# A change to a kernel

A Trainium2 kernel in raw Bass. Each change is traced through the code before it is run; then its result is given, and at the end why.

## The inputs

From the reference program:

~~~python
kernel_name = 'mk_gnn_resnorm_d2_gnn_r8_6564ee'
_drawn_inputs = setup_inputs
def setup_inputs(seed: int=0):
    np.random.seed(seed)
    _w = jnp.asarray
    def _rec_inputs():
        import jax
        import jax.numpy as jnp
        _gk = jax.random.key(seed)
        x = -0.000202 + 1 * jax.random.normal(jax.random.fold_in(_gk, 1), (12500, 256), jnp.float32)
        src = jax.random.randint(jax.random.fold_in(_gk, 2), (200000,), 0, 12500, jnp.int32)
        dst = jax.random.randint(jax.random.fold_in(_gk, 3), (200000,), 0, 12500, jnp.int32)
        _o = jnp.argsort(dst, stable=True)
        src = src[_o]
        dst = dst[_o]
        return (x, src, dst)
    x, src, dst = _rec_inputs()
    def _L0_gnn_setup():
        import jax, jax.numpy as jnp
        import numpy as np
        N_NODES = 3125
        N_EDGES = 50000
        D = 256
        key = jax.random.key(seed)
        k1, k2, k3, k4, k5 = jax.random.split(key, 5)
        feat = jax.random.normal(k1, (N_NODES, D), dtype=jnp.float32)
        src = jax.random.randint(k2, (N_EDGES,), 0, N_NODES, dtype=jnp.int32)
        dst = jax.random.randint(k3, (N_EDGES,), 0, N_NODES, dtype=jnp.int32)
        a = float(np.sqrt(6.0 / (D + D)))
        W1 = jax.random.uniform(k4, (D, D), minval=-a, maxval=a, dtype=jnp.float32)
        W2 = jax.random.uniform(k5, (D, D), minval=-a, maxval=a, dtype=jnp.float32)
        b = jnp.zeros((D,), dtype=jnp.float32)
        return {'feat': feat, 'W1': W1, 'W2': W2, 'b': b, 'src': src, 'dst': dst}
    _L0_gnn_all = _L0_gnn_setup()
    _L0_gnn_in = {k: v for k, v in _L0_gnn_all.items() if k in ('W1', 'W2', 'b')}
    del _L0_gnn_all
    def _L1_gnn_setup():
        import jax, jax.numpy as jnp
        import numpy as np
        N_NODES = 12500
        N_EDGES = 200000
        IN_DIM = 256
        OUT_DIM = 256
        key = jax.random.key(seed)
        k1, k2, k3 = jax.random.split(key, 3)
        x = jax.random.normal(k1, (N_NODES, IN_DIM), dtype=jnp.float32)
        limit = 0.1 * np.sqrt(6.0 / (IN_DIM + OUT_DIM))
        W = jax.random.uniform(k2, (OUT_DIM, IN_DIM), dtype=jnp.float32, minval=-limit, maxval=limit)
        b = jnp.zeros((OUT_DIM,), dtype=jnp.float32)
        edge_index = jax.random.randint(k3, (2, N_EDGES), 0, N_NODES, dtype=jnp.int64)
        return {'x': x, 'W': W, 'b': b, 'edge_index': edge_index}
    _L1_gnn_all = _L1_gnn_setup()
    _L1_gnn_in = {k: v for k, v in _L1_gnn_all.items() if k in ('W', 'b')}
    del _L1_gnn_all
    return {'x': x, 'src': src, 'dst': dst, 'L0_gnn_W1': _L0_gnn_in['W1'], 'L0_gnn_W2': _L0_gnn_in['W2'], 'L0_gnn_b': _L0_gnn_in['b'], 'L1_gnn_W': _L1_gnn_in['W'], 'L1_gnn_b': _L1_gnn_in['b']}
def setup_inputs(seed=0):
    import zlib
    import numpy as np
    out = dict(_drawn_inputs(seed))
    spreads = {'L0_gnn_b': (0.0, 0.8), 'L1_gnn_b': (0.0, 0.1)}
    factors = {'L0_gnn_W2': 3.893}
    for name, (base, spread) in spreads.items():
        noise = np.random.default_rng([zlib.crc32(name.encode()), seed]).standard_normal(out[name].shape)
        drawn = base * np.exp(spread * noise) if base else spread * noise
        out[name] = jnp.asarray(drawn.astype(out[name].dtype))
    for name, factor in factors.items():
        out[name] = (out[name] * factor).astype(out[name].dtype)
    return out
~~~

## The kernel

This version passes the check below. Parts that the changes do not touch are left out, as marked.

~~~python
import concourse.bass as bass
from concourse import mybir
from contextlib import ExitStack
F32, BF16, I32, U8 = mybir.dt.float32, mybir.dt.bfloat16, mybir.dt.int32, mybir.dt.uint8
ALU = mybir.AluOpType
ACT = mybir.ActivationFunctionType
AX = mybir.AxisListType
P = 128
D = 256
KF = D // P
NODES = 12500
EDGES = 200000
NW = -(-NODES // P)
NPAD = NW * P
LAST_ROWS = NODES - (NW - 1) * P
ROUNDS = NW // 2
U = 32
TILES = ROUNDS * U
GT = 8
GR = U // GT
GROUPS = TILES // GT
DW = D + 1
PITCH = 264
ACC_W = NW + 1
BLOCKS = -(-TILES // P)
FULL_TILES = EDGES // P
LAST_EDGES = EDGES - FULL_TILES * P
LAST_BLOCK_TILES = TILES - (BLOCKS - 1) * P
# ... lines 29 to 34 left out
SRC_BATCHES = (TILES - STEP_TILES) // HB
HI = NW
GPB = P // GT
LAST_K = 1
# ... lines 39 to 43 left out
ENDS = ROUNDS - 1
AHEAD = 3
HOTS = 4
SUMS = 4
QT = U // 4
FINAL = -(-EDGES // P) - (ROUNDS - 1) * U
X_CHUNKS = [(w, w + 7) for w in range(0, NW, 7)]
KEPT = 6
KEPT_ROUNDS = ROUNDS - 2
KEPT_TILES = KEPT * KEPT_ROUNDS
UNIT = 3
KEPT_UNITS = KEPT_TILES // UNIT
UNITS = U * PITCH // (UNIT * D)
# ... lines 57 to 59 left out
KE = KEPT * P
DUMP = NPAD
LOOP_FIRST = 2
HANDS = (ROUNDS - 3) // 2
# ... lines 64 to 70 stand in the diff
    table = [nc.dram_tensor("scaled_x", (NPAD, D), F32, kind="Internal").ap(),
             nc.dram_tensor("x1", (NPAD, D), F32, kind="Internal").ap()]
    kept = nc.dram_tensor("kept_rows", (KEPT_ROUNDS, P, KEPT * D), F32, kind="Internal").ap()
    row_bytes = nc.dram_tensor("hand_row_bytes", (ROUNDS - 1, P), I32, kind="Internal").ap()
    base_dram = nc.dram_tensor("group_bases", (BLOCKS * GPB,), I32, kind="Internal").ap()
    sums_dram = [nc.dram_tensor(f"sums{n}", (NPAD + P, DW), F32, kind="Internal").ap() for n in range(2)]
    with ExitStack() as ctx:
        def sb(name, shape, dt=F32):
            return ctx.enter_context(nc.sbuf_tensor(name, shape, dt))
        def sem(name):
            return ctx.enter_context(nc.semaphore(name))
        big = sb("big", [P, ACC_W * DW])
        acc = big[:, :].rearrange("p (w f) -> p w f", w=ACC_W)
        x_all = big[:, 0:NW * D].rearrange("p (w f) -> p w f", w=NW)
        ring = sb("ring", [P, U, PITCH])
        ring_flat = ring[:, :, :].rearrange("p u f -> p (u f)")
        early = [ring_flat[:, n * UNIT * D:(n + 1) * UNIT * D] for n in range(UNITS)]
        staging = big[:, NAT_AT:NW * D]
# ... lines 89 to 95 stand in the diff
        src_hi = sb("src_hi", [P, TILES], BF16)
        place_hot = dst_col[:, 0:KE]
        place_src = dst_col[:, KE:2 * KE].bitcast(I32)
        hot_space = sb("hot_space", [P, HOTS, GT, P])
# ... lines 100 to 102 left out
        digit_t = hot_space[:, :, :, :].rearrange("p b t n -> p (b t n)")[:, 0:TILES].bitcast(I32)
        lo_hot = [hot[:, n, :, 0:P] for n in range(2)]
        hi_hot = [hot[:, n, :, P:P + HI] for n in range(2)]
        steps = dst_rel[:, :].bitcast(BF16)[:, 0:2 * SB * (P + HI)].rearrange("p (n t j) -> p n t j", n=2, t=SB)
# ... lines 107 to 113 stand in the diff
        ones = sb("ones", [P, P])
        zeros = sb("zeros", [P, DW])
        dump_row = sb("dump_row", [P, 1])
        lane = sb("lane", [P, 1])
# ... lines 118 to 121 left out
        floor_i = sb("floor_i", [BLOCKS, GPB], I32)
        floor_late = sb("floor_late", [BLOCKS, GPB // GR, GR - LAST_K - 1], I32)
        floor_f = sb("floor_f", [BLOCKS, GPB])
        gmin_i = sb("gmin_i", [BLOCKS, GPB], I32)
        bad = sb("bad", [BLOCKS, 4])
        flag = sb("flag", [1, 1], I32)
        base_row = sb("base_row", [1, BLOCKS * GPB], I32)
        block_row = sb("block_row", [1, BLOCKS * GPB], I32)
# ... lines 130 to 132 left out
        r_kept = sb("r_kept", [P, KEPT * (KEPT_ROUNDS + 1)])
# ... lines 134 to 136 left out
        hand_src = [columns[0:1, :].bitcast(I32), between[0:1, :].bitcast(I32)]
# ... lines 138 to 145 left out
        sums_space = sb("sums_space", [P, KEPT * NW])
        sums_t = sums_space[:, 0:2 * DW].rearrange("p (s f) -> p s f", s=2)
        block_hot = sums_space[:, :].rearrange("p (b t n) -> p b t n", b=2, t=UNIT)
        hand_sources = x_t[0][0:ROUNDS - 1, 0:P].bitcast(I32)
# ... lines 150 to 155 left out
        scal = sb("scal", [P, 8])
        pair = [scal[:, 2 * n:2 * n + 2] for n in range(4)]
        stats = sb("stats", [P, 2, 6])
# ... lines 159 to 215 left out
        idx_ready = sem("idx_ready")
        rows_in = [sem(f"rows_in{u}") for u in range(U)]
        gather_turn = sem("gather_turn")
# ... lines 219 to 223 left out
        groups_done = sem("groups_done")
        groups_added = sem("groups_added")
        act_turn = sem("act_turn")
# ... lines 227 to 246 left out
        one_idx_ready = sem("one_idx_ready")
        row_in = sem("row_in")
        row_added = sem("row_added")
        tile_over = sem("tile_over")
        sums_zeroed = sem("sums_zeroed")
        block = ctx.enter_context(nc.Block())
        def group_no(layer, i, k):
# ... lines 254 to 259 stand in the diff
            return layer * FEW + h
        def one_row(layer, start):
            return table[layer].bitcast(U8).rearrange("n (a b) -> a (n b)", a=1)[:, bass.ds(start, ROW_BYTES)]
        @block.sync
        def _(sp):
            for s in range(2):
                sp.sem_inc(stored[s], 16)
            sp.dma_start(first_src[:, :], src[U * P:U * P + KE].rearrange("(t p) -> p t", p=P),
                         allow_slow_non_contiguous=True).then_inc(sources_in, 16)
            sp.dma_start(hand_sources, src[0:(ROUNDS - 1) * U * P].rearrange("(i t e) -> i t e", t=U, e=P)[:, HAND_U, :]
# ... lines 270 to 280 left out
            def load_x_chunk(first, end):
                if end * D > NAT_AT:
                    sp.wait_ge(x_padded, 1)
                whole = min(end, NW - 1)
                sp.dma_start(x_all[:, first:whole, :],
                             x[first * P:whole * P, :].rearrange("(w p) f -> p w f", p=P)).then_inc(x_loaded, 16)
                if end == NW:
# ... lines 288 to 300 left out
            def store_kept(n):
                place, half = n % UNITS, n % (KEPT // UNIT)
                sp.wait_ge(early_in[place], 16 * UNIT * (n // UNITS + 1))
                sp.dma_start(kept[n * UNIT // KEPT, :, half * UNIT * D:(half + 1) * UNIT * D],
# ... lines 305 to 315 left out
            def load_x(layer, m, w, s):
# ... lines 317 to 321 left out
                else:
                    sp.dma_start(x_t[s][:, :], x[bass.ds(w * P, P), :]).then_inc(x_in[s], 16)
            def store(layer, m, w, s):
                sp.wait_ge(out_ready[s], node_no(layer, m) + 1)
                if layer == 0:
                    sp.dma_start(table[1][bass.ds(w * P, P), :], out_t[s][:, :]).then_inc(stored[s], 16)
                elif isinstance(w, int) and w == NW - 1:
                    sp.dma_start(out[w * P:NODES, :], out_t[s][0:LAST_ROWS, :]).then_inc(stored[s], 16)
                else:
                    sp.dma_start(out[bass.ds(w * P, P), :], out_t[s][:, :]).then_inc(stored[s], 16)
            def load_x_last(layer):
                first = (NW - 2) * P
# ... lines 334 to 336 left out
                sp.dma_start(x_last[0], rows[first:first + P, :]).then_inc(x_in[0], 16)
                sp.dma_start(x_last[1][0:LAST_ROWS, :], rows[first + P:NODES, :]).then_inc(x_in[1], 16)
# ... lines 339 to 351 left out
            def layer_end(layer):
                for s in range(2):
                    sp.wait_ge(stored[s], 16 * ((layer + 1) * ROUNDS + 1))
                if layer == 0:
                    sp.sem_inc(table1_whole, 1)
            def sum_rows(layer, s, w):
                sp.dma_start(sums_t[:, s, :], sums_dram[layer][bass.ds(w * P, P), :]).then_inc(sums_in, 16)
            def load_kept(i):
                sp.wait_ge(groups_done, group_no(0, i - 1, 0) + 1)
                sp.dma_start(ring[:, 0:KEPT, 0:D], kept[bass.ds(i - 1, 1), :, :].rearrange(
                    "a p (t f) -> p (a t) f", t=KEPT)).then_inc(kept_in, 16)
# ... lines 363 to 367 left out
            def load_hand_src(layer, h):
                sp.dma_start(hand_src[0], row_bytes[bass.ds(2 * h, 1), :]).then_inc(hand_src_in[0], 16)
            def hand_part(layer, h, part, load_next=False):
                if part == 0:
                    sp.wait_ge(hand_src_in[0], 16 * hand_no(layer, h))
                    sp.sem_inc(sync_turn, 1)
                first = part * HAND_ROWS
# ... lines 375 to 383 left out
            def pass_hand(layer, h):
                sp.wait_ge(hand_in[0][layer], 16 * P * h)
                sp.sem_inc(sync_turn, 1)
                sp.wait_ge(groups_done, group_no(layer, 2 * h - 1, GR - 1) + 1)
                sp.dma_start(ring[:, HAND_U, 0:D], hand_rows[0].bitcast(F32)).then_inc(hand_over[0], 16)
            def hand_free(layer, h):
                sp.wait_ge(hand_over[0], 16 * hand_no(layer, h))
                sp.sem_inc(sync_turn, 1)
# ... lines 392 to 436 left out
            with sp.Else():
                sp.wait_ge(acc_zeroed, 1)
                for n in range(2):
                    sp.dma_start(sums_dram[n][0:NPAD, :].rearrange("(p w) f -> p (w f)", p=P),
                                 big[:, 0:NW * DW]).then_inc(sums_zeroed, 16)
                    sp.dma_start(sums_dram[n][NPAD:NPAD + P, :], zeros[:, :]).then_inc(sums_zeroed, 16)
                for layer in range(2):
                    sp.wait_ge(tile_over, (layer + 1) * TILES + 1)
# ... lines 445 to 448 left out
                    with sp.Fori(0, ROUNDS - 2) as m:
# ... lines 450 to 452 left out
                    next_pair(layer, ROUNDS - 2)
                    for s in range(2):
                        sum_rows(layer, s, NW - 2 + s)
                    for s in range(2):
                        store(layer, ROUNDS - 1, NW - 2 + s, s)
                    layer_end(layer)
        @block.gpsimd
        def _(g):
            nc.gpsimd.iota(lane[:, :], pattern=[[0, 1]], base=0, channel_multiplier=1,
                           allow_small_or_imprecise_dtypes=True).then_inc(consts_made, 1)
            nc.gpsimd.iota(floor_i[:, :], pattern=[[2 * P, GPB // GR], [0, GR]], base=-2 * P,
                           channel_multiplier=2 * P * (GPB // GR)).then_inc(consts_made, 1)
            nc.gpsimd.iota(floor_late[:, :, :], pattern=[[2 * P, GPB // GR], [0, GR - LAST_K - 1]], base=0,
                           channel_multiplier=2 * P * (GPB // GR)).then_inc(consts_made, 1)
# ... lines 467 to 478 left out
                                    pattern=[[-1, P]], channel_multiplier=1).then_inc(consts_made, 1)
            nc.gpsimd.affine_select(out=lower[:, :], in_=lower[:, :], compare_op=ALU.is_gt, fill=0.0, base=0,
                                    pattern=[[-1, P]], channel_multiplier=1).then_inc(consts_made, 1)
            for n, (value, offset) in enumerate(((0.25, 0), (-0.25, 1), (0.25, 1 - P))):
# ... lines 483 to 494 stand in the diff
                    g.wait_ge(kept_out[place], 16 * (n // (UNITS * UNIT)))
                tile = (n // KEPT + 1) * U + n % KEPT
                sources = first_src[:, n:n + 1] if n < KEPT else src_col[:, tile:tile + 1]
                g.indirect_dma_start(early[place][:, t * D:(t + 1) * D], None, x,
                                     bass.IndirectOffsetOnAxis(ap=sources, axis=0)).then_inc(early_in[place], 16)
            g.wait_ge(sources_in, 32)
            for n in range(KEPT):
                gather_kept(n)
            g.wait_ge(edges_in_cols, 1)
            for n in range(KEPT, KEPT_TILES):
# ... lines 505 to 511 stand in the diff
            disordered = g.value_load(flag[0:1, 0:1], min_val=0, max_val=1)
            with g.If(disordered == 0):
# ... lines 514 to 536 stand in the diff
                for layer in range(2):
                    if layer == 1:
                        g.wait_ge(table1_whole, 1)
                    with g.Fori(0, TILES) as t:
# ... lines 541 to 551 stand in the diff
        @block.scalar
        def _(act):
            for n in range(2):
                act.wait_ge(edges_turned, 1 + n)
                cols = banks[:, 4 * n:4 * n + 4, :].rearrange("p a b -> p (a b)")[:, 0:TILES]
# ... lines 557 to 564 stand in the diff
                for t in range(tiles):
                    for digit, (first, size) in enumerate(((0, P), (P, HI))):
                        last = nc.scalar.activation(steps[:, half, t, first:first + size], columns[:, 0:size], ACT.Sign,
                                                    bias=step_digits[:, digit, bass.ds(n * SB + t, 1)], scale=-1.0)
                last.then_inc(steps_made, 1)
            act.wait_ge(step_digits_made, 1)
            with act.Fori(0, STEP_BATCHES // 2) as b:
# ... lines 572 to 578 left out
            for first, end in X_CHUNKS:
                for w in range(end - (end - first) * 2 // 5, end):
                    last = nc.scalar.activation(x_all[:, w, :], x_all[:, w, :], ACT.Copy, scale=r[:, w:w + 1])
                last.then_inc(x_scaled_act, 1)
            for c, (first, end) in enumerate(X_CHUNKS):
                act.wait_ge(x_scaled, c + 1)
                act.sem_inc(act_turn, 1)
                nc.scalar.dma_start(table[0][first * P:end * P, :].rearrange("(w p) f -> p w f", p=P),
                                    x_all[:, first:end, :]).then_inc(table_stored[c], 16)
            act.wait_ge(w_turned, 1)
            nc.scalar.copy(wt_s[:, :, :], banks[:, 0, :].rearrange("p (k o) -> p k o", k=KF)).then_inc(w_copied, 1)
            for c, (first, end) in enumerate(X_CHUNKS):
                if c % 2 == 1:
                    act.wait_ge(table_stored[c], 16)
# ... lines 593 to 603 stand in the diff
                nc.scalar.copy(acc[:, bass.ds(2 * m, 2), :],
                               zeros[:, :].unsqueeze(1).to_broadcast([P, 2, DW])).then_inc(acc_zeroed, 1)
            def take_sums(m, sums):
                act.sem_inc(act_turn, 1)
                nc.scalar.copy(halves[:, :, 0, :], sums[:, :, 0:D]).then_inc(sums_taken, 1)
            def take_turned(layer, m):
                parts = 2 if layer == 0 else 1
                for s in range(2):
                    act.wait_ge(halves_turned, 2 * node_no(layer, m) + s + 1)
                    if s == 0:
                        act.wait_ge(projected, 2 * node_no(layer, m) + 2)
                    act.sem_inc(act_turn, 1)
                    nc.scalar.copy(a_t[s][:, 0:parts, :, :].rearrange("p h k n -> p (h k n)"),
                                   turned[s][:, 0:parts * D]).then_inc(a_ready[s], 1)
            def roots(layer, m):
                if layer == 0:
                    act.wait_ge(square_ready, m + 1)
                    nc.scalar.activation(pair[2], pair[1], ACT.Sqrt).then_inc(norm_ready, 1)
                act.wait_ge(var_ready, node_no(layer, m) + 1)
                nc.scalar.activation(pair[3], mv[:, :, 1], ACT.Sqrt, bias=epsilon[:, 0:1]).then_inc(var_rooted, 1)
            def load_hand_src(layer, h):
                i = 2 * h + 1 if layer else SPAN * h + 1
                nc.scalar.dma_start(hand_src[1], row_bytes[bass.ds(i, 1), :]).then_inc(hand_src_in[1], 16)
            def load_starts(layer, h, part, load_next):
                first = part * HAND_ROWS
                _, starts = nc.values_load_multi_w_load_instructions(
                    hand_src[1][:, first:first + HAND_ROWS], engines=[mybir.EngineType.Activation], min_val=0,
                    max_val=(NODES - 1) * ROW_BYTES,
                    skip_runtime_bounds_check_because="a source is a node's number, as for the gathers")
# ... lines 633 to 641 stand in the diff
                first, end = ACT_BLOCKS[layer][block]
                for n in range(first, end):
                    place = first_row + n
                    nc.scalar.dma_start(hand_rows[1][place:place + 1, :].bitcast(U8),
                                        one_row(layer, starts[n % HAND_ROWS])).then_inc(hand_in[1][layer], 16)
            def pass_hand(layer, h):
                act.wait_ge(hand_in[1][layer], 16 * P * h)
                act.sem_inc(act_turn, 1)
# ... lines 650 to 686 stand in the diff
                for c in range(len(X_CHUNKS)):
                    act.wait_ge(table_stored[c], 16)
                act.wait_ge(ints_stored, 32)
                act.sem_inc(act_turn, 1)
                for layer in range(2):
                    if layer == 1:
# ... lines 693 to 719 stand in the diff
                    take_turned(layer, ENDS)
                    roots(layer, ENDS - 1)
                    if layer == 0:
                        for m in range(ENDS - 1, ROUNDS):
                            clear_sums(m)
                    roots(layer, ENDS)
            with act.Else():
                for layer in range(2):
# ... lines 728 to 734 stand in the diff
                            take_sums(m, sums_t)
                        take_turned(layer, m)
                        roots(layer, m)
        @block.vector
        def _(v):
            def ordered():
                v.drain()
            def hot_batch(n, batch, half):
                v.wait_ge(hot_used, n + 1)
                for digit, hots, size in ((src_lo, lo_hot, P), (src_hi, hi_hot, HI)):
                    vals = digit[:, bass.ds(batch * HB, HB)]
                    last = nc.vector.tensor_tensor(hots[half], lane_row[:, 0:size].unsqueeze(1).to_broadcast([P, HB, size]),
                                                   vals.unsqueeze(2).to_broadcast([P, HB, size]), ALU.is_equal)
                last.then_inc(hot_made, 1)
            v.sem_inc(groups_added, SUMS)
# ... lines 750 to 760 left out
            nc.vector.tensor_scalar(digit_t, src_col[:, 0:TILES], P - 1, None, ALU.bitwise_and)
# ... lines 762 to 764 left out
            nc.vector.tensor_scalar(digit_t, src_col[:, 0:TILES], P.bit_length() - 1, None, ALU.arith_shift_right)
# ... lines 766 to 768 left out
            for n, digit in enumerate((src_lo, src_hi)):
                last = nc.vector.tensor_scalar(step_digits[:, n, :], digit[:, TILES - STEP_TILES:TILES], 0.5, None,
# ... lines 771 to 804 left out
            for c, (first, end) in enumerate(X_CHUNKS):
# ... lines 806 to 809 left out
                v.sem_inc(x_scaled, 1)
# ... lines 811 to 883 left out
            nc.vector.memset(ring[:, :, D:DW], 1.0).then_inc(ring_ones, 1)
            def load_block(i, k):
                return v.value_load(block_row[0:1, bass.ds(i * GR + k, 1)], min_val=0, max_val=NW - 1)
            def add_group(layer, i, k, block):
                v.wait_ge(groups_done, group_no(layer, i, k) + 1)
                for n in range(2):
                    here = big[:, bass.ds((block + n) * DW, DW)]
                    last = nc.vector.scalar_tensor_tensor(here, group_sum(k % SUMS), here_mask[:, n, bass.ds(i * GR + k, 1)],
                                                          here, ALU.mult, ALU.add)
                last.then_inc(groups_added, 1)
# ... lines 894 to 905 left out
            def finish_sums(layer, m, sums, xs=x_now, mask=scal, results=project):
                for s in range(2):
                    v.wait_ge(stored[s], 16 * (node_no(layer, m) + 1))
                if layer == 0:
# ... lines 910 to 922 left out
                    v.sem_inc(square_ready, 1)
# ... lines 924 to 940 left out
            def moments(layer, m, xs=x_now):
# ... lines 942 to 957 left out
                v.sem_inc(var_ready, 1)
# ... lines 959 to 966 left out
            def round_(layer, i, sums, ended, find=False, last=False):
                block = load_block(i, 0)
                for k in range(GR):
                    first_tile = i * U + (k + AHEAD) * GT
                    if find and k == FIND_K + 1:
                        find_r(i + 1)
                        ordered()
                        group_hot_scaled(i + 1, (k + AHEAD) % HOTS)
                    elif not last or k == 0:
                        group_hot(first_tile, (k + AHEAD) % HOTS)
                    if find and k == FIND_K:
                        make_places(i + 1)
                    add_group(layer, i, k, block)
                    if k < GR - 1:
                        block = load_block(i, k + 1)
                    ordered()
                    if ended and k == 0:
                        finish_sums(layer, i - 2, acc[:, bass.ds(2 * i - 4, 2), :])
                        moments(layer, i - 2)
                    if ended and k == LAST_K:
                        norm(layer, i - 2)
                    if sums and k == LAST_K and layer == 0:
                        mix(i - 1, acc[:, bass.ds(2 * i - 2, 2), :])
# ... lines 990 to 993 left out
            with v.If(disordered == 0):
                v.wait_ge(acc_zeroed_act, 1)
                ordered()
                for layer in range(2):
                    if layer == 1:
                        v.wait_ge(acc_zeroed, ROUNDS)
                    round_(layer, 0, False, False, layer == 0)
                    round_(layer, 1, True, False, layer == 0)
                    with v.Fori(2, KEPT_ROUNDS) as i:
                        round_(layer, i, True, True, layer == 0)
                    round_(layer, KEPT_ROUNDS, True, True)
                    round_(layer, ROUNDS - 1, True, True, last=True)
                    if layer == 0:
                        mix(ENDS, acc[:, NW - 2:NW, :], x_last, mask_last[:, :], last=True)
                    finish_sums(layer, ENDS - 1, acc[:, NW - 4:NW - 2, :])
                    moments(layer, ENDS - 1)
                    norm(layer, ENDS - 1)
                    finish_sums(layer, ENDS, acc[:, NW - 2:NW, :], x_last, mask_last, project_last)
                    moments(layer, ENDS, x_last)
                    norm(layer, ENDS)
                    if layer == 0:
                        for k in range(1, GR):
                            group_hot(TILES + (k - 1) * GT, (k + AHEAD) % HOTS)
            with v.Else():
                v.wait_ge(acc_zeroed_act, 1)
                ordered()
                v.sem_inc(acc_zeroed, 1)
                for layer in range(2):
                    with v.Fori(0, TILES) as t:
                        n = layer * TILES + t
                        v.wait_ge(tile_over, n + 1)
                        nc.vector.tensor_copy(scal[:, 5:6], dst_col[:, bass.ds(t, 1)]).then_inc(dcol_ready, 1)
                        ordered()
                        v.wait_ge(drow_spread, n + 1)
                        nc.vector.tensor_scalar(same(ring), banks[:, 0, 0:P], scal[:, 5:6], None,
                                                ALU.is_equal).then_inc(same_ready, 1)
                        ordered()
                        nc.vector.tensor_tensor_reduce(out=ring[:, 3, 0:P], in0=same(ring), in1=lower[:, :], scale=1.0,
                                                       scalar=0.0, op0=ALU.mult, op1=ALU.add, accum_out=scal[:, 6:7])
                        ordered()
                        nc.vector.tensor_scalar(scal[:, 6:7], scal[:, 6:7], 0.0, None, ALU.is_equal)
                        nc.vector.tensor_tensor(scal[:, 7:8], scal[:, 5:6], dump_row[:, :], ALU.subtract)
                        ordered()
# ... lines 1037 to 1043 stand in the diff
                        v.sem_inc(comb_ready, 1)
                    with v.Fori(0, ROUNDS) as m:
                        v.wait_ge(sums_in, 32 * (node_no(layer, m) + 1))
                        if layer == 0:
                            mix(m, sums_t)
# ... lines 1049 to 1052 left out
        def _(pe):
            pe.sem_inc(hot_used, 2)
            pe.sem_inc(steps_used, 2)
            pe.sem_inc(projected, 2)
# ... lines 1057 to 1064 left out
            def hist_batch(n, half, first, last_one):
                pe.wait_ge(hot_made, n + 1)
                for t in range(HB):
                    last = nc.tensor.matmul(hist, lo_hot[half][:, t, :], hi_hot[half][:, t, :],
                                            start=first and t == 0, stop=last_one and t == HB - 1)
                last.then_inc(hot_used, 1)
            def step_batch(n, half, first, last_one, tiles=SB):
                pe.wait_ge(steps_made, n + 1)
                for t in range(tiles):
                    last = nc.tensor.matmul(step_sums, steps[:, half, t, 0:P], steps[:, half, t, P:P + HI],
                                            start=first and t == 0, stop=last_one and t == tiles - 1)
# ... lines 1076 to 1084 left out
            def span(n, first):
                for half in range(2):
                    hist_batch(2 * n + half, half, first and half == 0, False)
# ... lines 1088 to 1118 left out
            def products(layer, m, results=project):
                weights = (w1_s, w2_s) if layer == 0 else (wt_s,)
                for s in range(2):
                    pe.wait_ge(a_ready[s], node_no(layer, m) + 1)
                    parts = [(a_t[s][:, h, k, :], w[:, k, :]) for h, w in enumerate(weights) for k in range(KF)]
# ... lines 1124 to 1132 left out
            def round_(layer, i, finish, end=U, with_kept=False, find=False, last_one=False, over=None, h=0, plain=0):
                for k in range(GR):
                    pe.wait_ge(dst_hot_made, group_no(layer, i, k) + 1)
                    pe.wait_ge(groups_added, group_no(layer, i, k) + 1)
                    tiles = range(k * GT, min((k + 1) * GT, end))
                    for u in tiles:
                        if with_kept and u < KEPT:
                            pe.wait_ge(kept_in, 16 * i)
                        elif u < KEPT:
                            rounds_before = (layer * 2 + i) if layer else (0 if isinstance(i, int) and i == 0 else 1)
                            pe.wait_ge(rows_in[u], 16 * (rounds_before + 1))
                        elif u == HAND_U and over == 0:
                            pe.wait_ge(hand_over[0], 16 * hand_no(layer, h))
                        elif u == HAND_U and over == 1:
                            pe.wait_ge(hand_over[1], 16 * act_hand_no(layer, h))
                        elif u == HAND_U:
                            pe.wait_ge(rows_in[u], 16 * (layer * (3 + FEW) + plain))
                        else:
                            rounds_before = layer * (ROUNDS if u < FINAL else ROUNDS - 1) + i
                            pe.wait_ge(rows_in[u], 16 * (rounds_before + 1))
                        last = nc.tensor.matmul(group_sum(k % SUMS), dst_hot[:, k % HOTS, u - k * GT, :], ring[:, u, 0:DW],
                                                start=u == tiles[0], stop=u == tiles[-1])
                        if u == tiles[-1]:
                            last.then_inc(groups_done, 1)
                        if find and u == FIND_U - 1:
                            find_places(i + 1)
                        if finish and u == (LAST_TURN_U if last_one else TURN_U) - 1:
                            if find:
                                pe.wait_ge(r_kept_made, i + 1)
                            turn_halves(layer, i - 1)
                        if finish and u == (LAST_MIX_U if last_one else U) - 1:
                            products(layer, i - 1)
# ... lines 1165 to 1169 left out
            with pe.If(disordered == 0):
                for layer in range(2):
                    first = layer == 0
# ... lines 1173 to 1193 left out
            with pe.Else():
                for layer in range(2):
                    with pe.Fori(0, TILES) as t:
# ... lines 1197 to 1201 left out
                        pe.wait_ge(row_in, 16 * (n + 1))
# ... lines 1203 to 1225 left out
~~~

## The check

Each version is built for the chip and then run in the instruction-level simulator with its race detector on. The run must end, and the outputs must be finite and agree with the reference within bounds. A version can fail by a data race, a semaphore race, a deadlock, NaN or inf, wrong values, a read of memory that it has not written, or a refusal by the build. The simulator fills memory that was never written with NaN and refuses most reads of bytes that still belong to an earlier tile.

## Change 1, to the kernel above

~~~diff
--- before.py
+++ after.py
@@ -64,7 +64,8 @@
 HAND_U = U - 1
 HAND_ROWS = 32
 SPAN = 4
-FEW = (ROUNDS - 1) // SPAN - 1
+SPANS = (ROUNDS - 1) // SPAN - 1
+FEW = SPANS
 ACT_BLOCKS = (((0, 16), None, None, (16, 32)), ((0, 24), (24, 32), (32, 48), (48, 64)))
 ROW_BYTES = 4 * D
 def gnn(nc, x, src, dst, w1, w2, b0, wl, b1, out):
@@ -89,7 +90,7 @@
         nat = [staging[:, n * BLOCKS * P:(n + 1) * BLOCKS * P] for n in range(2)]
         nat_i = [staging[:, (2 + n) * BLOCKS * P:(3 + n) * BLOCKS * P].bitcast(I32) for n in range(2)]
         first_src = sb("first_src", [P, KEPT], I32)
-        src_col = sb("src_col", [P, TILES + U], I32)
+        src_col = sb("src_col", [P, TILES], I32)
         dst_col = sb("dst_col", [P, TILES])
         dst_rel = sb("dst_rel", [P, TILES + AHEAD * GT])
         src_lo = sb("src_lo", [P, TILES], BF16)
@@ -107,7 +108,7 @@
         halves = sb("halves", [P, 2, 2, D])
         step_digits = halves[:, :, :, :].rearrange("p s h f -> p (s h f)")[:, 0:2 * STEP_TILES].rearrange(
             "p (d t) -> p d t", d=2)
-        idx = sb("idx", [P, U], I32)
+        idx = sb("idx", [P, 2, U], I32)
         ident = sb("ident", [P, P])
         lower = sb("lower", [P, P])
         between = sb("between", [P, P])
@@ -254,6 +255,8 @@
             return layer * GROUPS + i * GR + k
         def node_no(layer, m):
             return layer * ROUNDS + m
+        def idx_buf(layer, i):
+            return (layer * ROUNDS + i) % 2
         def hand_no(layer, h):
             return layer * HANDS + h
         def act_hand_no(layer, h):
@@ -483,12 +486,17 @@
                 g.wait_ge(consts_made, 13 + n)
                 nc.gpsimd.affine_select(out=between[:, :], in_=between[:, :], compare_op=ALU.not_equal, fill=value,
                                         base=offset, pattern=[[-1, P]], channel_multiplier=1).then_inc(consts_made, 1)
-            def gather_quarter(layer, i, q, end=U, first=0):
-                g.wait_ge(idx_ready, (layer * ROUNDS + i) * 4 + q + 1)
+            def gather_round(layer, i, n, end=U, first=0, ahead=True):
+                g.wait_ge(idx_ready, layer * ROUNDS + i + 1)
                 g.sem_inc(gather_turn, 1)
-                for u in range(max(q * QT, first), min((q + 1) * QT, end)):
-                    g.indirect_dma_start(ring[:, u, 0:D], None, table[layer],
-                                         bass.IndirectOffsetOnAxis(ap=idx[:, u:u + 1], axis=0)).then_inc(rows_in[u], 16)
+                for q in range(4):
+                    if ahead:
+                        g.wait_ge(groups_done, group_no(layer, i - 1, q) + 1)
+                        g.sem_inc(gather_turn, 1)
+                    for u in range(max(q * QT, first), min((q + 1) * QT, end)):
+                        g.indirect_dma_start(ring[:, u, 0:D], None, table[layer],
+                                             bass.IndirectOffsetOnAxis(ap=idx[:, idx_buf(layer, n), u:u + 1],
+                                                                       axis=0)).then_inc(rows_in[u], 16)
             def gather_kept(n):
                 place, t = n // UNIT % UNITS, n % UNIT
                 if t == 0 and n >= UNITS * UNIT:
@@ -505,7 +513,6 @@
                 gather_kept(n)
             for place in range(UNITS):
                 g.wait_ge(kept_out[place], 16 * len(range(place, KEPT_UNITS, UNITS)))
-            g.wait_ge(idx_ready, 4)
             for c in range(len(X_CHUNKS)):
                 g.wait_ge(table_stored[c], 16)
             g.wait_ge(flag_made, 1)
@@ -514,23 +521,15 @@
                 for layer in range(2):
                     if layer == 1:
                         g.wait_ge(table1_whole, 1)
-                    for i in range(2):
-                        for q in range(4):
-                            gather_quarter(layer, i, q, first=KEPT if layer == 0 and i == 1 else 0)
-                    if layer == 0:
-                        for i in range(2, SPAN):
-                            for q in range(4):
-                                gather_quarter(layer, i, q, U if i % 2 else HAND_U, KEPT)
-                        with g.Fori(1, FEW + 1) as h:
-                            for n in range(SPAN):
-                                for q in range(4):
-                                    gather_quarter(layer, SPAN * h + n, q, U if n == SPAN - 1 else HAND_U, KEPT)
-                    else:
-                        with g.Fori(LOOP_FIRST, ROUNDS - 1) as i:
-                            for q in range(4):
-                                gather_quarter(layer, i, q, HAND_U)
-                    for q in range(4):
-                        gather_quarter(layer, ROUNDS - 1, q, FINAL)
+                    first = 0 if layer else KEPT
+                    gather_round(layer, 0, 0, ahead=layer == 1)
+                    gather_round(layer, 1, 1, first=first)
+                    for i in range(2, SPAN):
+                        gather_round(layer, i, i, HAND_U if layer or i % 2 == 0 else U, first)
+                    with g.Fori(1, SPANS + 1) as h:
+                        for n in range(SPAN):
+                            gather_round(layer, SPAN * h + n, n, HAND_U if layer or n < SPAN - 1 else U, first)
+                    gather_round(layer, ROUNDS - 1, ROUNDS - 1, FINAL)
             with g.Else():
                 g.wait_ge(sums_zeroed, 64)
                 g.sem_inc(tile_over, 1)
@@ -541,11 +540,11 @@
                         g.wait_ge(one_idx_ready, layer * TILES + t + 1)
                         g.sem_inc(gather_turn, 1)
                         g.indirect_dma_start(ring[:, 0, 0:D], None, table[layer],
-                                             bass.IndirectOffsetOnAxis(ap=idx[:, 0:1], axis=0)).then_inc(row_in, 16)
+                                             bass.IndirectOffsetOnAxis(ap=idx[:, 0, 0:1], axis=0)).then_inc(row_in, 16)
                         g.wait_ge(comb_ready, layer * TILES + t + 1)
                         g.sem_inc(gather_turn, 1)
                         g.indirect_dma_start(sums_dram[layer],
-                                             bass.IndirectOffsetOnAxis(ap=idx[:, 1:2], axis=0), ring[:, 1, 0:DW], None,
+                                             bass.IndirectOffsetOnAxis(ap=idx[:, 0, 1:2], axis=0), ring[:, 1, 0:DW], None,
                                              compute_op=ALU.add).then_inc(row_added, 16)
                         g.wait_ge(row_added, 16 * (layer * TILES + t + 1))
                         g.sem_inc(tile_over, 1)
@@ -557,8 +556,7 @@
                 nc.scalar.copy((src_col[:, 0:TILES], dst_col[:, :])[n], cols).then_inc(edges_in_cols, 1)
             act.wait_ge(consts_made, 16)
             act.drain()
-            nc.scalar.copy(src_col[:, TILES:TILES + U], src_col[:, 0:U])
-            nc.scalar.copy(idx[:, :], src_col[:, 0:U]).then_inc(idx_ready, 4)
+            nc.scalar.copy(idx[:, 0, :], src_col[:, 0:U]).then_inc(idx_ready, 1)
             def step_batch(n, half, tiles=SB):
                 act.wait_ge(steps_used, n + 1)
                 act.sem_inc(act_turn, 1)
@@ -593,11 +591,13 @@
                     whole = big[:, first * D:end * D].rearrange("p (w f) -> p w f", f=D)
                     last = nc.scalar.copy(whole, zeros[:, 0:D].unsqueeze(1).to_broadcast([P, end - first, D]))
             last.then_inc(acc_zeroed_act, 1)
-            def refill(layer, i, q):
-                act.wait_ge(groups_done, group_no(layer, i, q) + 1)
-                act.sem_inc(act_turn, 1)
-                nc.scalar.copy(idx[:, q * QT:(q + 1) * QT],
-                               src_col[:, bass.ds(i * U + U + q * QT, QT)]).then_inc(idx_ready, 1)
+            def next_idx(layer, i, n):
+                if layer or not (isinstance(i, int) and i == 0):
+                    act.wait_ge(groups_done, group_no(layer, i - 1, GR - 1) + 1)
+                    act.sem_inc(act_turn, 1)
+                first = 0 if isinstance(i, int) and i == ROUNDS - 1 else i * U + U
+                nc.scalar.copy(idx[:, idx_buf(layer, n + 1), :],
+                               src_col[:, bass.ds(first, U)]).then_inc(idx_ready, 1)
             def clear_sums(m):
                 act.wait_ge(mixed, 2 * m + 2)
                 act.sem_inc(act_turn, 1)
@@ -633,9 +633,10 @@
                 if load_next:
                     load_hand_src(layer, h + 1)
                 return starts
-            def hand_free(layer, h):
+            def hand_loaded(layer, h):
                 act.wait_ge(hand_src_in[1], 16 * act_hand_no(layer, h))
                 act.sem_inc(act_turn, 1)
+            def hand_free(layer, h):
                 act.wait_ge(hand_over[1], 16 * (act_hand_no(layer, h) - 1))
                 act.sem_inc(act_turn, 1)
             def hand_block(layer, first_row, block, starts):
@@ -650,37 +651,39 @@
                 act.wait_ge(groups_done, group_no(layer, 2 * h if layer else SPAN * h, GR - 1) + 1)
                 act.sem_inc(act_turn, 1)
                 nc.scalar.dma_start(ring[:, HAND_U, 0:D], hand_rows[1].bitcast(F32)).then_inc(hand_over[1], 16)
-            def round_(layer, i, sums, ended, last=False, hand=None, share=0, passed=None):
-                if passed is not None:
-                    pass_hand(layer, passed)
+            def round_(layer, i, n, sums, ended, last=False, hand=None, share=0, passed=None):
                 parts = 2 if layer else 1
                 first_row = share * parts * HAND_ROWS
                 load_next = (share + 1) * parts == P // HAND_ROWS and not (isinstance(hand, int) and
                                                                          hand == (HANDS if layer else FEW))
-                for q in range(4):
-                    if hand is not None and q == 0:
-                        if share == 0:
-                            hand_free(layer, hand)
-                        starts = load_starts(layer, hand, share * parts, load_next and parts == 1)
-                        hand_block(layer, first_row, 0, starts)
-                    if sums and q == LAST_K + 1:
-                        if layer == 0 and not last:
-                            clear_sums(i - 1)
-                        elif layer == 1:
-                            act.wait_ge(groups_added, group_no(layer, i, LAST_K + 1) + SUMS)
-                            take_sums(i - 1, acc[:, bass.ds(2 * i - 2, 2), :])
-                    if hand is not None and q == 2 and parts == 2:
-                        starts = load_starts(layer, hand, share * parts + 1, load_next)
-                        hand_block(layer, first_row, 2, starts)
-                    if sums and q == (LAST_K + 1 if last else GR - 1):
-                        take_turned(layer, i - 1)
-                    if hand is not None and q == 3:
-                        hand_block(layer, first_row, 3, starts)
-                    refill(layer, i, q)
-                    if ended and q == 0:
-                        roots(layer, i - 2)
-                    if hand is not None and q == 0 and parts == 2:
-                        hand_block(layer, first_row, 1, starts)
+                if hand is not None:
+                    if share == 0:
+                        hand_loaded(layer, hand)
+                    starts = load_starts(layer, hand, share * parts, load_next and parts == 1)
+                if passed is not None:
+                    pass_hand(layer, passed)
+                if hand is not None:
+                    if share == 0:
+                        hand_free(layer, hand)
+                    hand_block(layer, first_row, 0, starts)
+                if not (last and layer):
+                    next_idx(layer, i, n)
+                if ended:
+                    roots(layer, i - 2)
+                if hand is not None and parts == 2:
+                    hand_block(layer, first_row, 1, starts)
+                if sums and layer == 0 and not last:
+                    clear_sums(i - 1)
+                if sums and layer == 1:
+                    act.wait_ge(groups_added, group_no(layer, i, LAST_K + 1) + SUMS)
+                    take_sums(i - 1, acc[:, bass.ds(2 * i - 2, 2), :])
+                if hand is not None and parts == 2:
+                    starts = load_starts(layer, hand, share * parts + 1, load_next)
+                    hand_block(layer, first_row, 2, starts)
+                if sums:
+                    take_turned(layer, i - 1)
+                if hand is not None:
+                    hand_block(layer, first_row, 3, starts)
             act.wait_ge(flag_made, 1)
             disordered = act.value_load(flag[0:1, 0:1], min_val=0, max_val=1)
             with act.If(disordered == 0):
@@ -693,27 +696,27 @@
                         act.wait_ge(table1_whole, 1)
                         act.sem_inc(act_turn, 1)
                     load_hand_src(layer, 1)
-                    round_(layer, 0, False, False)
-                    round_(layer, 1, True, False, hand=1)
+                    round_(layer, 0, 0, False, False)
+                    round_(layer, 1, 1, True, False, hand=1)
                     if layer == 0:
-                        round_(layer, 2, True, True, hand=1, share=1)
-                        round_(layer, 3, True, True, hand=1, share=2)
+                        round_(layer, 2, 0, True, True, hand=1, share=1)
+                        round_(layer, 3, 1, True, True, hand=1, share=2)
                         with act.Fori(1, FEW) as h:
-                            round_(layer, SPAN * h, True, True, hand=h, share=3)
-                            round_(layer, SPAN * h + 1, True, True, hand=h + 1, passed=h)
-                            round_(layer, SPAN * h + 2, True, True, hand=h + 1, share=1)
-                            round_(layer, SPAN * h + 3, True, True, hand=h + 1, share=2)
-                        round_(layer, SPAN * FEW, True, True, hand=FEW, share=3)
-                        round_(layer, SPAN * FEW + 1, True, True, passed=FEW)
-                        round_(layer, SPAN * FEW + 2, True, True)
-                        round_(layer, SPAN * FEW + 3, True, True)
+                            round_(layer, SPAN * h, 0, True, True, hand=h, share=3)
+                            round_(layer, SPAN * h + 1, 1, True, True, hand=h + 1, passed=h)
+                            round_(layer, SPAN * h + 2, 0, True, True, hand=h + 1, share=1)
+                            round_(layer, SPAN * h + 3, 1, True, True, hand=h + 1, share=2)
+                        round_(layer, SPAN * FEW, 0, True, True, hand=FEW, share=3)
+                        round_(layer, SPAN * FEW + 1, 1, True, True, passed=FEW)
+                        round_(layer, SPAN * FEW + 2, 0, True, True)
+                        round_(layer, SPAN * FEW + 3, 1, True, True)
                     else:
                         with act.Fori(1, HANDS) as h:
-                            round_(layer, 2 * h, True, True, hand=h, share=1)
-                            round_(layer, 2 * h + 1, True, True, hand=h + 1, passed=h)
-                        round_(layer, 2 * HANDS, True, True, hand=HANDS, share=1)
-                        round_(layer, 2 * HANDS + 1, True, True, passed=HANDS)
-                    round_(layer, ROUNDS - 1, True, True, last=True)
+                            round_(layer, 2 * h, 0, True, True, hand=h, share=1)
+                            round_(layer, 2 * h + 1, 1, True, True, hand=h + 1, passed=h)
+                        round_(layer, 2 * HANDS, 0, True, True, hand=HANDS, share=1)
+                        round_(layer, 2 * HANDS + 1, 1, True, True, passed=HANDS)
+                    round_(layer, ROUNDS - 1, ROUNDS - 1, True, True, last=True)
                     if layer == 1:
                         act.wait_ge(groups_added, 2 * GROUPS + SUMS)
                         take_sums(ENDS, acc[:, NW - 2:NW, :])
@@ -728,7 +731,7 @@
                     with act.Fori(0, TILES) as t:
                         act.wait_ge(tile_over, layer * TILES + t + 1)
                         act.sem_inc(act_turn, 1)
-                        nc.scalar.copy(idx[:, 0:1], src_col[:, bass.ds(t, 1)]).then_inc(one_idx_ready, 1)
+                        nc.scalar.copy(idx[:, 0, 0:1], src_col[:, bass.ds(t, 1)]).then_inc(one_idx_ready, 1)
                     with act.Fori(0, ROUNDS) as m:
                         if layer == 1:
                             act.wait_ge(sums_in, 32 * (node_no(layer, m) + 1))
@@ -1037,7 +1040,7 @@
                         nc.vector.scalar_tensor_tensor(scal[:, 7:8], scal[:, 7:8], scal[:, 6:7], dump_row[:, :],
                                                        ALU.mult, ALU.add)
                         ordered()
-                        nc.vector.tensor_copy(idx[:, 1:2], scal[:, 7:8])
+                        nc.vector.tensor_copy(idx[:, 0, 1:2], scal[:, 7:8])
                         v.wait_ge(combined, n + 1)
                         nc.vector.tensor_copy(ring[:, 1, 0:DW], banks[:, 1, 0:DW])
                         ordered()
~~~

### Trace

1. Hunks, in order.
 - `SPANS` is named and `FEW = SPANS`; the value is unchanged.
 - `src_col` goes from `TILES + U` to `TILES` columns.
 - `idx` goes from `[P, U]` to `[P, 2, U]`.
 - `idx_buf` is new: the parity of the global round number.
 - `gather_quarter` becomes `gather_round`: one wait on `idx_ready` per round, plus four waits on `groups_done`.
 - The standalone `g.wait_ge(idx_ready, 4)` goes.
 - The gather schedule is rewritten for both layers.
 - The Else branch uses `idx[:, 0, ...]` on gpsimd, scalar and vector.
 - The first scalar copy fills buffer 0 and adds 1; the copy of the `src_col` tail goes.
 - `refill` becomes `next_idx`.
 - `hand_free` splits into `hand_loaded` and `hand_free`.
 - Scalar `round_` loses its quarter loop; its calls gain `n`.

2. Constants. NW = 98, ROUNDS = 49, U = 32, TILES = 1568, GR = 4, GT = QT = 8, GROUPS = 196. SPANS = 48 // 4 - 1 = 11. HANDS = 23. FINAL = 1563 - 1536 = 27. Space: `src_col` loses 128 bytes a partition and `idx` gains 128, so the total does not move.

3. Do the `idx_ready` counts match? The first copy gives 1, and gather (0,0) wants 1. Scalar round i of layer 0 adds one, giving i + 2, and gather i + 1 wants i + 2. Round 48 of layer 0 takes `first = 0` and gives 50; gather (1,0) wants 49 + 0 + 1 = 50. Layer 1 round 47 gives 49 + 47 + 2 = 98; gather (1,48) wants 98. The last layer 1 round is skipped by `if not (last and layer)`, and no wait asks for 99. Only the scalar engine adds to this semaphore, in order. Closed.

4. Do writer and reader use the same buffer? Writer (0,0) with n = 0 uses `idx_buf(0, 1)` = 1; gather (0,1) reads 1. Writer (0,48) uses 49 % 2 = 1; gather (1,0) reads 49 % 2 = 1. Writer (1,0) uses 50 % 2 = 0; gather (1,1) reads 0. Loop calls replace i by its parity: the scalar loops pass 0, 1, 0, 1 for `SPAN * h + ...` and 0, 1 for `2 * h`; gathers pass 0..3 for `SPAN * h + n`. SPAN is even, so parities agree, and the index is a Python integer. Closed.

5. Is a buffer overwritten while a gather still reads it? `next_idx(layer, i)` writes the buffer of round i - 1, after `group_no(layer, i - 1, GR - 1) + 1`. A gather's index reading is over when its `rows_in[u]` has its 16. PE waits on that for each tile gathered in the round. Kept and handed tiles are not gathered in those rounds: first = KEPT for layer 0 rounds 1 to 47, and HAND_U as end where a hand is passed. In the last round both sides stop at 27. The matmuls complete in program order, as the Trainium skill's tensor engine page states, so the increment on a group's last matmul covers the earlier ones. Layer 0, i = 0 has no wait but writes buffer 1 for the first time. Layer 1, i = 0 waits for 196 - 1 + 1 = 196, the end of layer 0, before it writes buffer 0, used by round 48. Closed.

6. Does a gather overwrite ring rows in use? Quarter q covers tiles 8q to 8q + 7, exactly group q. `g.wait_ge(groups_done, group_no(layer, i - 1, q) + 1)` covers their last reader. For (1,0) the value is 192 + q + 1, the last layer 0 round. For (0,0) `ahead` is false, and the `kept_out` waits precede. Tiles 0 to 5 of (0,48) start after group (47,0), which consumed the kept rows. Closed for data.

7. Does slot 31 keep its schedule? Layer 0 gathers it in rounds 0, 1, 3, 7, ..., 47: three plus eleven, which is the `3 + FEW` in PE's wait. Rounds 2 and 4h, 4h + 2 get the sync hand and 4h + 1 the scalar hand. Layer 1 gathers it in rounds 0 and 1 only; 2 and 3 use HAND_U as `layer or ...` is true. The loop h = 1..11 covers rounds 4..47 in both layers, and round 48 follows. Nothing is skipped or gathered twice.

8. Is the shortened `src_col` read past its end? `next_idx` at i = 47 reads 1536 to 1567, the final columns. Round 48 reads from 0 instead. `gather_kept` at n = 281 reads tile 47 * 32 + 5 = 1509. The visible digit reads stop at TILES. Closed.

9. Initial index write: `src_col` is filled by scalar copies, then `act.drain()`, then the copy into `idx[:, 0, :]`. `next_idx(0, 0)` reads columns 32 to 63 of the same drained tensor. All U columns of each buffer are written before its gather, whose wait on `idx_ready` now stands inside `gather_round`. Removing the early wait leaves no reader uncovered in the ordered branch.

10. Hands on the scalar engine. At round 4h + 1 the new order is `hand_loaded(h+1)`, `load_starts`, `pass_hand(h)`, `hand_free`, `hand_block`. Could starts be stale? The load of row h + 1 was issued in round 4h with share 3, and `hand_loaded` waits for it. Could rows of h + 1 overwrite h? `hand_free(h+1)` asks for h completed passes before the first `hand_block`, so no. The next source load is issued only after the register loads of the current one. In layer 1, blocks 0 and 1 finish with the first 32 starts before the second `load_starts`; blocks 2 and 3 use the second.

11. Deadlock? PE round i + 1 needs `next_idx(i)`, which waits for PE round i - 1 only, plus a possible `pass_hand` that waits for round i - 1 too (round SPAN*h when i = SPAN*h + 1). Scalar round i - 1 ends at `take_turned(i - 2)`, which PE serves inside round i - 1. `roots(i - 2)` waits on vector work after group (i,0); its gathers already have their index. `take_turned` needs `halves_turned` from PE's round i, and PE's `products` comes after that. No wait turns back on a later scalar instruction. Closed.

12. Did the removed refill waits guard other data? `clear_sums(i - 1)` still waits for `mixed`, raised by `mix(i - 1)`, which follows `add_group(i, 1)`; the body of `mix` is left out. `take_sums` keeps its `groups_added` wait, and `halves` was released by the earlier `halves_turned` wait. Layer 1 gathers also wait on `table1_whole`, so the end of layer 0 cannot be overrun.

13. Else branch: column uses are consistent there. The vector's write of `idx[:, 0, 1:2]` lost gpsimd's direct wait on the first copy. `acc_zeroed_act`, which the vector waits for in that branch, is raised by a later copy of the scalar engine and so covers the first copy, and `dst` is argsorted in the inputs, so `disordered == 0` is the expected branch.

14. Weighing: no fault is found. The riskiest new access is the scalar copy into an index buffer two rounds back; it is closed by `act.wait_ge(groups_done, group_no(layer, i - 1, GR - 1) + 1)` together with PE's `rows_in` waits. The residual risk lies in left-out lines and register limits. The forecast is a pass.

Verdict before the run: it passes the check (chance of passing: 83 in 100).

### Result

The version passed the check. It also gave the right result on a Trainium2 chip.

## Why change 1 passed

A near version was refused by the build:

~~~text
AssertionError: ran out of SBUF while allocating tensor stats (dt.float32[128, 2, 6]); need 48B, have 0B (base=229344, top=229344)
  line 1226, in kernel: gnn(nc, *args, result)
  line 159, in gnn: stats = sb("stats", [P, 2, 6])
  line 80, in sb: return ctx.enter_context(nc.sbuf_tensor(name, shape, dt))
~~~

From that version to this one:

~~~diff
--- before.py
+++ after.py
@@ -91,5 +91,5 @@
         nat_i = [staging[:, (2 + n) * BLOCKS * P:(3 + n) * BLOCKS * P].bitcast(I32) for n in range(2)]
         first_src = sb("first_src", [P, KEPT], I32)
-        src_col = sb("src_col", [P, TILES + U], I32)
+        src_col = sb("src_col", [P, TILES], I32)
         dst_col = sb("dst_col", [P, TILES])
         dst_rel = sb("dst_rel", [P, TILES + AHEAD * GT])
@@ -557,5 +557,4 @@
             act.wait_ge(consts_made, 16)
             act.drain()
-            nc.scalar.copy(src_col[:, TILES:TILES + U], src_col[:, 0:U])
             nc.scalar.copy(idx[:, 0, :], src_col[:, 0:U]).then_inc(idx_ready, 1)
             def step_batch(n, half, tiles=SB):
@@ -597,6 +596,7 @@
                     act.wait_ge(groups_done, group_no(layer, i - 1, GR - 1) + 1)
                     act.sem_inc(act_turn, 1)
+                first = 0 if isinstance(i, int) and i == ROUNDS - 1 else i * U + U
                 nc.scalar.copy(idx[:, idx_buf(layer, n + 1), :],
-                               src_col[:, bass.ds(i * U + U, U)]).then_inc(idx_ready, 1)
+                               src_col[:, bass.ds(first, U)]).then_inc(idx_ready, 1)
             def clear_sums(m):
                 act.wait_ge(mixed, 2 * m + 2)
~~~

The tightest place is SBUF space. The change doubles `idx` to `[P, 2, U]`, which adds 32 × 4 = 128 bytes a partition. The near version kept `src_col` at `TILES + U` columns and was refused at `stats`: "need 48B, have 0B (base=229344, top=229344)". `stats` is `[P, 2, 6]` in float32, 2 × 6 × 4 = 48 bytes, and nothing was left for it. The deciding rule, one allocation limit per partition, comes from the message.

`src_col = sb("src_col", [P, TILES], I32)` gives back 32 × 4 = 128 bytes, so the two allocations together stay at the size they had in the passing kernel.

Those 32 columns held a copy of round 0's sources, read when layer 0's last round prepared layer 1's first. At i = 48 the old index `i * U + U` is 1568, which is now the end of the buffer. `first = 0 if isinstance(i, int) and i == ROUNDS - 1 else i * U + U` reads the original columns 0 to 31 instead. Round 47 reads 1536 to 1567, the last columns.

Reuse of an index buffer is kept by `act.wait_ge(groups_done, group_no(layer, i - 1, GR - 1) + 1)`: PE waited on `rows_in` for that round's gathers before its matmuls.

The trace in hindsight. The forecast was right. Step 2 carries the point that the near run bears out: `src_col` loses 128 bytes and `idx` gains 128, so the total holds. Step 8 closes the other half, with 1536 to 1567 as the last columns read and 0 used for round 48. Recounted, the `idx_ready` values 50 and 98, 281's tile 1509 and slot 31's three plus eleven gathers all hold. Step 12 leaned on the unprinted body of `mix`, and step 13 on sorted input for the branch taken. The pass settles the order of scalar work in the branch that this input takes, which the sorted `dst` makes the ordered one by expectation; the lines that compute `flag` are not printed, and the pass says nothing of the other branch.

To carry over. When a buffer is doubled in a kernel whose SBUF is nearly full, add up the bytes gained and freed; where a padded tail is freed, check the last trip's index into it.
